# A change to a kernel

A Trainium2 kernel in raw Bass. Each change is traced through the code before it is run; then its result is given, and at the end why.

## The inputs

From the reference program:

~~~python
kernel_name = 'mk_gnn_preln_d4_gnn_r32_31c411'
~~~

The reference program's inputs, by name, type and shape:

~~~text
x: float32 [256, 512]
src: int32 [8192]
dst: int32 [8192]
edge_attr_20: float32 [8192, 20]
edge_attr_3: float32 [8192, 3]
edge_attr_64: float32 [8192, 64]
edge_type_8: int32 [8192]
edge_weight: float32 [8192]
L0_gnn_W: float32 [512, 512]
L0_gnn_b: float32 [512]
L1_gnn_W: float32 [512, 512]
L1_gnn_a_src: float32 [8, 64]
L1_gnn_a_dst: float32 [8, 64]
L1_gnn_et_emb: float32 [8, 8]
L1_gnn_ln_gamma: float32 [512]
L1_gnn_ln_beta: float32 [512]
L2_gnn_W_in2f_s: float32 [128, 128]
L2_gnn_W_in2f_v: float32 [128, 128]
L2_gnn_Wf1: float32 [20, 128]
L2_gnn_bf1: float32 [128]
L2_gnn_Wf2: float32 [128, 768]
L2_gnn_bf2: float32 [768]
L2_gnn_W1_s: float32 [256, 128]
L2_gnn_W1_v: float32 [256, 128]
L2_gnn_W2_s: float32 [128, 128]
L2_gnn_W2_v: float32 [128, 128]
L3_gnn_W1: float32 [1088, 512]
L3_gnn_b1: float32 [512]
L3_gnn_W2: float32 [512, 512]
L3_gnn_b2: float32 [512]
L3_gnn_W3: float32 [1024, 512]
L3_gnn_b3: float32 [512]
L3_gnn_W4: float32 [512, 512]
L3_gnn_b4: float32 [512]
L3_gnn_gamma: float32 [512]
L3_gnn_beta: float32 [512]
~~~

## The kernel

This version passes the check below. Parts that the changes do not touch are left out, as marked.

~~~python
from contextlib import ExitStack
import numpy as np
import concourse.bass as bass
from concourse import mybir
F32 = mybir.dt.float32
F32R = mybir.dt.float32r
BF16 = mybir.dt.bfloat16
I32 = mybir.dt.int32
U8 = mybir.dt.uint8
ALU = mybir.AluOpType
ACT = mybir.ActivationFunctionType
AX = mybir.AxisListType.X
P = 128
N = 256
NH = N // P
E = 8192
C = 512
KC = C // P
T = E // P
G = 4
GE = G * P
NG = T // G
HD = 8
F = 128
RBF = 20
LN_EPS = 1e-5
# ... lines 27 to 29 left out
BANK = 512
CE = 1024
NCH = E // CE
DIGIT = 8
NDIG = 32 // DIGIT
NQ = 16
QT = 16
NB = T // QT
PART = 32
KP = 10
FILTER_A = (0, 2, 5, 8, 11, 14, 17, 20, 22)
FILTER_R = (22, 24, 26, 28, 30, 32, 34, 37, 40)
def gnn_stack(nc, d, out, layers=4):
    with ExitStack() as ctx:
        sems = {}
        def sem(name):
            if name not in sems:
                sems[name] = ctx.enter_context(nc.semaphore(name))
            return sems[name]
        def sb(name, shape, dt=F32):
            return ctx.enter_context(nc.sbuf_tensor(name, shape, dt))
        def under(name, words, dt=BF16):
            with nc.sbuf_tensor(name, [P, words * (2 if dt == BF16 else 1)], dt) as t:
                return t
        PS = ctx.enter_context(nc.psum_tensor("PS", [P, 8 * BANK], F32))
        def bank(k, n=1):
            return PS[:, k * BANK:(k + n) * BANK]
# ... lines 57 to 65 left out
        rows8 = nc.dram_tensor("rows8", (2, E), U8, kind="Internal").ap()
        ew = sb("ew", [P, T])
        X = sb("X", [P, NH, C])
        Hn = sb("Hn", [P, NH, C])
        WN = sb("WN", [P, KC, C])
        LW = sb("LW", [P, 8, C])
        V = sb("V", [P, 4, C])
        U = sb("U", [P, 3584])
# ... lines 74 to 77 left out
        l2_table = nc.dram_tensor("l2_filter_w", (T, P, C), F32, kind="Internal").ap()
# ... lines 79 to 81 left out
        ST = sb("ST", [P, 2, NH, GE], F32R)
        DT_16 = under("DT_16", 2 * NH * GE)
        DT = sb("DT", [P, 2, NH, GE], F32R)
        EN_16 = under("EN_16", 2 * G * N)
        EN = sb("EN", [P, 2, G, N], F32R)
        TAB_16 = under("TAB_16", 4 * NH * C)
        TAB = sb("TAB", [P, 2, 2, NH, C], F32R)
        MSG_16 = under("MSG_16", 4 * 1024)
        MSG = sb("MSG", [P, 2, 2, 1024], F32R)
        HT_16 = under("HT_16", 4 * KC * GE)
        HT = sb("HT", [P, 2, 2, KC, GE], F32R)
# ... lines 93 to 98 left out
        WEA = sb("WEA", [P, 2, C], F32R)
        EA_32 = under("EA_32", 2 * GE, F32)
        EA = sb("EA", [P, 2, GE], F32R)
        EB_16 = under("EB_16", 2 * GE)
        EB = sb("EB", [P, 2, GE], F32R)
        ones = sb("ones", [P, P], F32R)
        L = sb("L", [P, T, HD])
        NT = sb("NT", [P, 2 * NH, 3, HD], BF16)
        MX = sb("MX", [P, NH, 3, HD], BF16)
# ... lines 108 to 111 left out
        EMB = sb("EMB", [P, 3, HD], BF16)
# ... lines 113 to 116 left out
        fT = EA_32[0:RBF].rearrange("p (b e) -> p b e", b=2)
        raw_f = MSG_16[:].bitcast(F32)[:, 0:2 * C].rearrange("p (a b) -> p a b", a=2)
        Wf1 = sb("Wf1", [RBF, F])
        bf1 = sb("bf1", [P, 1])
# ... lines 121 to 125 left out
        def u(off, *shape):
            n = int(np.prod(shape))
            a = U[:, off:off + n]
            if len(shape) == 2:
                a = a.rearrange("p (a b) -> p a b", a=shape[0])
            if len(shape) == 3:
                a = a.rearrange("p (a b c) -> p a b c", a=shape[0], b=shape[1])
            return a
        f = lambda ap: ap.bitcast(F32)
        def flat(t):
            names = "abcd"[:len(t.shape) - 1]
            return t[:].rearrange(f"p {' '.join(names)} -> p ({' '.join(names)})")
# ... lines 138 to 166 left out
        l2_w = [WN[:, k].rearrange("p (a b) -> p a b", a=4) for k in range(4)]
        soft = [TAB_16[:].bitcast(F32)[:, 3072 + k * C:3072 + (k + 1) * C] for k in range(2)]
        UA = [u(0, 2, C), u(1024, 2, C)]
        l3_buf = {"a": [u(m * GE, GE) for m in range(G)], "b": [u(2048 + k * C, C) for k in range(2)]}
        l2_agg = u(0, NH, 8, F)
        aggT = WN[:].rearrange("p a b -> p (a b)").rearrange("p (a b) -> p a b", a=8)
        SV = u(2048, 4, N)
# ... lines 174 to 176 left out
        r_y, r_v, r_sq = u(3090, T), u(3090 + T, T), u(3090 + 2 * T, T, 3)
        uppers = lambda k: NQ if k else NQ // 2
        def filter_hid(g):
            if g < KP:
                return [EN[:, g % 2, 2 * k:2 * k + 2].rearrange("p a b -> p (a b)") for k in range(2)]
            return [HT[:, g % 2, k, 0] for k in range(2)]
        def filter_bank(t):
            return bank(3 + t % 2) if t < KP * G else bank(6)
        def filter_stage(t):
            if t < KP * G:
                return WN[:, t % 4], f"filter_out{t % 4}", t // 4
            n = t - KP * G
            return u(2304 + n % 2 * C, C), f"filter_late{n % 2}", n // 2
        def loop_tile(t):
            n = (t - 1) // 2
            return KP * G + n if t > 0 and t % 2 and n < T - KP * G else None
        def loop_group(t):
            g = KP + (t + 4) // 8
            return g if t % 8 == 4 and g < NG else None
        RSQRT = ("n0", "r2", "deg", "n1", "n1o", "n2", "n3", "n3o")
        NORMS = ("n0", "n1", "n2", "n3")
        TURNS = ("n0", "n1", "n2", "n3", "n3a", "n3u")
        LAG = 5
        def l3_tile(g, m):
            n = g * G + m - LAG
            if isinstance(g, int) and not 0 <= n < T:
                return None
            return n, (m - LAG) % G
        def l3_units(g, steps, a):
            for m in range(steps):
                if a:
                    yield "a", g * G + m, m
                if l3_tile(g, m) is not None:
                    yield ("b",) + l3_tile(g, m)
        def l3_bank(kind, n, j):
            if kind == "a":
                return bank(j)
            return bank(j) if isinstance(n, int) and n >= T - G else bank(4 + j % 2)
        def l3_scratch(kind, n, j):
            if kind == "a" or isinstance(n, int) and n >= T - G:
                return l3_buf["a"][j]
            return l3_buf["b"][j % 2]
        class Chain:
            def __init__(self, eng, name):
                self.eng, self.sem, self.n = eng, sem(name), 0
            def __call__(self, ins):
                self.n += 1
                ins.then_inc(self.sem, 1)
                self.eng.wait_ge(self.sem, self.n)
        def load(eng, dst, src, name):
            eng.dma_start(dst, src).then_inc(sem("in_" + name), 16)
        def row(ap):
            return ap.partition_broadcast(P)
        @block.sync
        def _(sp):
# ... lines 232 to 261 left out
            def rbf(g):
                if g >= 2:
                    sp.wait_ge(sem("f_h_ps"), g - 1)
                sp.dma_start(fT[:, g % 2], d["ea20T"][:, g * GE:(g + 1) * GE]).then_inc(sem(f"in_rbf{g % 2}"), 16)
            def filter_store(t):
                stage, name, _ = filter_stage(t)
                sp.wait_ge(sem("f_ev"), t + 1)
                sp.dma_start(l2_table[t], stage).then_inc(sem(name), 16)
            sp.wait_ge(sem("rows8"), 16)
# ... lines 271 to 277 left out
                def types(i, b, wait):
                    c = i * 2 + b
                    if wait:
                        sp.wait_ge(sem("l1a_onehots"), c - 1)
                    sp.dma_start(typ[:, b], d["type_rows"][:, bass.ds(c * CE, CE)]).then_inc(sem(f"in_type{b}"), 16)
# ... lines 283 to 305 left out
            if layers > 2:
                def filter_load(t):
                    if t >= 4:
                        sp.wait_ge(sem("l2_msg"), t - 3)
                    else:
                        sp.wait_ge(sem(f"filter_out{t}"), 16 * KP)
                    if t >= KP * G:
                        _, name, k = filter_stage(t)
                        sp.wait_ge(sem(name), 16 * (k + 1))
                    sp.dma_start(WN[:, t % 4], l2_table[t]).then_inc(sem(f"in_filter{t % 4}"), 16)
# ... lines 316 to 335 left out
                def feats(g, wait):
                    if wait:
                        sp.wait_ge(sem("l3_ea"), g)
                    for r in range(2):
                        sp.dma_start(ea_raw[64 * r:64 * r + 64, :],
                                     d["ea64T"][:, bass.ds(g * GE, GE)]).then_inc(sem("in_ea"), 16)
# ... lines 342 to 352 left out
        def _(pool):
# ... lines 354 to 361 left out
            def onehot_T(dst, row_, b, g):
                for h in range(NH):
                    last = pool.tensor_scalar(dst[:, b, h], row_[:, g * GE:(g + 1) * GE], node_col[:, h:h + 1], None,
                                              ALU.is_equal)
                return last
            def filter_low(g):
                hi, lo = filter_hid(g)
                pool.wait_ge(sem("f_hi"), g + 1)
                pool.tensor_tensor(lo, soft[g % 2], f(hi), ALU.subtract).then_inc(sem("f_lo"), 1)
            if layers > 2:
                pool.wait_ge(sem("f_split_hi"), 1)
# ... lines 373 to 378 left out
                def sources(g, b, wait):
                    if wait:
                        pool.wait_ge(sem("l1_hs_ps"), g * G - G)
                    onehot_T(ST, src_row, b, g).then_inc(sem("l1_st"), 1)
# ... lines 383 to 387 left out
            if layers > 2:
                def both_ends(g, b, wait):
                    if wait:
                        pool.wait_ge(sem("l2_g_ps"), g * G - G)
                    onehot_T(DT, dst_row, b, g).then_inc(sem("l2_onehots"), 1)
                    if wait:
                        pool.wait_ge(sem("l2_scat"), g * G - G)
                    else:
                        pool.wait_ge(sem("l1_scat"), T - G + b * G)
                    for j in range(G):
                        t = g * G + j
                        last = pool.tensor_scalar(EN[:, b, j], node_row[:], src_col[:, t:t + 1], None, ALU.is_equal)
                    last.then_inc(sem("l2_en"), 1)
                for g in range(NG):
# ... lines 402 to 404 left out
                    elif g % 2 == 0 and g and KP + g // 2 < NG:
                        filter_low(KP + g // 2)
            if layers > 3:
                pool.wait_ge(sem("l1a_ps"), NCH)
                pool.memset(f(EB[:]), 1.0).then_inc(sem("l3_eb"), 1)
        @block.scalar
        def _(act):
            chain = Chain(act, "act_chain")
            act.preload_act_table_set("natural_log_exp_and_others")
            def rsqrt_guess(tag, v, y):
                act.wait_ge(sem("rsqrt_v"), RSQRT.index(tag) + 1)
                chain(act.activation(y, v, ACT.Ln))
                act.activation(y, y, ACT.Exp, scale=-0.5).then_inc(sem("rsqrt_y"), 1)
            def norm(tag):
                rsqrt_guess(tag, rs[:, 0], rs[:, 1])
            def transposed(tag, k0, dst):
                for q in range(2):
                    act.wait_ge(sem("turned_ps"), 2 * TURNS.index(tag) + q + 1)
                    act.activation(dst[:, 2 * q:2 * q + 2, :].rearrange("p a b -> p (a b)"), bank(k0 + q),
                                   ACT.Copy).then_inc(sem("turned"), 1)
            act.wait_ge(sem("in_idx_runs"), 16)
            act.activation(idx_bytes[:], idx_runs, ACT.Copy).then_inc(sem("idx_bytes"), 1)
            def sources(t0, t1):
                fl = lambda a: a.rearrange("p a b -> p (a b)")
                for t in range(t0, t1, G):
                    for j in range(t, t + G):
                        last = act.activation(fl(SN16[1][:, j:j + 1]), node_row16[:], ACT.Square,
                                              bias=src_neg[:, T // 2 + j:T // 2 + j + 1])
                    chain(last)
                    act.activation(fl(SN16[1][:, t:t + G]), fl(SN16[1][:, t:t + G]), ACT.Relu, bias=1.0,
                                   scale=-1.0).then_inc(sem("l0_sources"), 1)
            norm("n0")
# ... lines 437 to 440 left out
            if layers > 2:
                rsqrt_guess("r2", r_v, r_y)
            sources(3 * G, T // 2)
            rsqrt_guess("deg", rs[:, 0], rs[:, 1])
            if layers > 2:
                act.wait_ge(sem("in_l2_filter"), 48)
                act.wait_ge(sem("fills"), 3)
                act.activation(WF2[:, 0], raw_f[:, 0], ACT.Copy)
                act.activation(BF2[0:1], raw_f[0:1, 1], ACT.Copy)
                act.activation(BF2[32:33], raw_f[32:33, 1], ACT.Copy).then_inc(sem("f_split_hi"), 1)
            def filter_soft(g):
                hi, _ = filter_hid(g)
                act.wait_ge(sem("f_h_ps"), g + 1)
                if g >= 2:
                    act.wait_ge(sem("f_lo"), g - 1)
                act.activation(soft[g % 2], bank(7), ACT.Softplus, bias=bf1[:, 0:1]).then_inc(sem("f_y"), 1)
                act.wait_ge(sem("f_y"), g + 1)
                if g >= 2:
                    act.wait_ge(sem("f_w_ps"), (g - 1) * G)
                act.activation(soft[g % 2], soft[g % 2], ACT.Identity, bias=mlog2[:, 0:1]).then_inc(sem("f_ssp"), 1)
                act.wait_ge(sem("f_ssp"), g + 1)
                act.activation(hi, soft[g % 2], ACT.Copy).then_inc(sem("f_hi"), 1)
            def filter_evict(t):
                stage, name, k = filter_stage(t)
                act.wait_ge(sem("f_w_ps"), t + 1)
                if k:
                    act.wait_ge(sem(name), 16 * k)
                act.activation(stage, filter_bank(t), ACT.Copy, scale=ew[:, t:t + 1]).then_inc(sem("f_ev"), 1)
            if layers > 1:
                norm("n1")
                transposed("n1", 3, hT)
                act.wait_ge(sem("l1_h_ps"), 1)
                for h in range(NH):
                    act.activation(TAB[:, 0, 0, h], bank(5 + h), ACT.Copy).then_inc(sem("l1_tab_hi"), 1)
                if layers > 2:
                    act.preload_act_table_set("softplus")
                    act.wait_ge(sem("in_l2_weights"), 80)
                    act.wait_ge(sem("in_ew"), 16)
                    filter_soft(0)
                    filter_soft(1)
                    for t in range(KP * G):
                        filter_evict(t)
                        if t % G == G - 1 and t // G + 2 < KP:
                            filter_soft(t // G + 2)
                    act.preload_act_table_set("natural_log_exp_and_others")
                act.wait_ge(sem("l1_shift"), 1)
                act.activation(L[:], L[:], ACT.Exp).then_inc(sem("l1_p"), 1)
                def onehots_E(g, b, free):
                    if free:
                        act.wait_ge(sem("l1_scat"), g * G - G)
                    act.activation(EN[:, b].rearrange("p a b -> p (a b)"),
                                   EN16[:, bass.ds(g * G, G)].rearrange("p a b -> p (a b)"),
                                   ACT.Copy).then_inc(sem("l1_en"), 1)
                def tile(t, q, free):
                    act.wait_ge(sem("l1_msg"), t + 1)
                    if free:
                        act.wait_ge(sem("l1_scat"), t - 1)
                    act.activation(MSG[:, q, 0, 0:C], l1_m[:, q], ACT.Copy).then_inc(sem("l1_hi"), 1)
                def group(i, b, first, last):
                    g = i * 2 + b
                    for j in range(G):
                        tile(g * G + j, j % 2, not (first and b == 0 and j < 2))
                        if j == 1 and not (last and b == 1):
                            onehots_E(g + 1, 1 - b, not (first and b == 0))
                act.wait_ge(sem("l1_mg_ps"), 1)
                onehots_E(0, 0, False)
# ... lines 507 to 514 left out
            if layers > 2:
# ... lines 516 to 521 left out
                for k in range(NH):
                    act.wait_ge(sem("l2_tab_ps"), k + 1)
                    act.activation(TAB[:, 0, 0, k], bank(5 + k), ACT.Copy,
                                   scale=float(1.0 / np.sqrt(F))).then_inc(sem("l2_tab"), 1)
                def high(t, q, free):
                    act.wait_ge(sem("l2_msg"), t + 1)
                    act.wait_ge(sem("l2_outer"), t + 1)
                    if free:
                        act.wait_ge(sem("l2_scat"), t - 1)
                    act.activation(MSG[:, q, 0], l2_m[:, q, 0:8].rearrange("p a b -> p (a b)"),
                                   ACT.Copy).then_inc(sem("l2_hi"), 1)
                def outer(t, q, free):
                    act.wait_ge(sem("l2_sW"), t + 1)
                    if free:
                        act.wait_ge(sem("l2_lo"), t - 1)
                    for k in range(3):
                        last = act.activation(l2_m[:, q, 2 + k], l2_m[:, q, 8], ACT.Copy,
                                              scale=Yv[:, bass.ds(t, 1), k])
                    last.then_inc(sem("l2_outer"), 1)
                def group(i, b, first, last):
                    g = i * 2 + b
                    for j in range(G):
                        t = g * G + j
                        start = first and b == 0
                        outer(t, j % 2, not (start and j < 2))
                        high(t, j % 2, not (start and j < 2))
                        if loop_group(t - 1) is not None:
                            filter_soft(loop_group(t - 1))
                        if loop_tile(t - 1) is not None:
                            filter_evict(loop_tile(t - 1))
                filter_soft(KP)
                group(0, 0, True, False)
                group(0, 1, False, False)
                for i in range(1, NG // 2 - 1):
                    group(i, 0, False, False)
                    group(i, 1, False, False)
                group(NG // 2 - 1, 0, False, False)
                group(NG // 2 - 1, 1, False, True)
                act.wait_ge(sem("l2_aggT_ps"), 1)
                for k in (0, 3):
                    act.activation(aggT[:, 2 * k:2 * k + 2].rearrange("p a b -> p (a b)"), bank(4 + k),
                                   ACT.Copy).then_inc(sem("l2_aggT_act"), 1)
                act.wait_ge(sem("l2_S_ps"), 1)
                act.wait_ge(sem("filter_late1"), 16 * (T - KP * G) // 2)
                act.activation(s2[:, 0], bank(4)[:, 0:N], ACT.Softplus).then_inc(sem("l2_S_ln"), 1)
                act.preload_act_table_set("natural_log_exp_and_others")
            if layers > 3:
# ... lines 569 to 571 left out
                for w in range(2):
                    act.wait_ge(sem("l3_tab_ps"), w + 1)
                    for h in range(NH):
                        act.activation(TAB[:, w, 0, h], bank((5, 1)[w] + h), ACT.Copy).then_inc(sem("l3_tab_hi"), 1)
                def activated(kind, n, j, p):
                    y = l3_scratch(kind, n, j)
                    if kind == "a":
                        act.wait_ge(sem("l3a_ps"), n + 1)
                        hi, x = HT[:, p, 0, j], bank(j)
                        if n >= 2 * G:
                            act.wait_ge(sem("l3b_ps"), n - j - G)
                    else:
                        act.wait_ge(sem("l3b_x"), n + 1)
                        hi, x = MSG[:, j // 2, 0, j % 2 * C:(j % 2 + 1) * C], y
# ... lines 586 to 591 left out
                def body(g, p, steps=G, a=True):
                    for kind, n, j in l3_units(g, steps, a):
                        activated(kind, n, j, p)
# ... lines 595 to 607 left out
        def _(pe):
            def transpose_nodes(tag, src, k0):
                pe.wait_ge(sem("h_ready"), NORMS.index(tag) + 1)
                for k in range(KC):
                    for h in range(NH):
                        o = bank(k0 + k // 2)[:, (k % 2) * N + h * P:(k % 2) * N + h * P + P]
                        m = pe.transpose(o, src[:, h, k * P:(k + 1) * P], ident[:])
                    if k % 2:
                        m.then_inc(sem("turned_ps"), 1)
            def node_mm(k0, xT, w, nk=KC, w0=0, start=True, stop=True):
                for h in range(NH):
                    for k in range(nk):
                        m = pe.matmul(bank(k0 + h), xT[:, k, h * P:(h + 1) * P], w[:, w0 + k, :],
                                      start=start and k == 0, stop=stop and k == nk - 1)
                return m
            def both(o, lhsT, hi, lo, start, stop, skip=False):
                pe.matmul(o, lhsT, hi, start=start, stop=False, skip_group_check=skip)
                return pe.matmul(o, lhsT, lo, start=False, stop=stop, skip_group_check=skip)
# ... lines 626 to 639 left out
            pe.wait_ge(sem("l0_adj"), 1)
            for h in range(NH):
                for k in range(NH):
                    m = pe.matmul(bank(2)[:, h:h + 1], adjT[:, k, h * P:(h + 1) * P], one_col[:, 0:1],
                                  start=k == 0, stop=k == NH - 1)
            m.then_inc(sem("l0_deg"), 1)
            pe.wait_ge(sem("l0_hW"), 1)
            for h in range(NH):
                for k in range(NH):
                    m = pe.matmul(bank(h), adjT[:, k, h * P:(h + 1) * P], hW[:, k, :], start=k == 0, stop=k == NH - 1)
            m.then_inc(sem("l0_ps"), 1)
            def filter_hidden(g):
                pe.wait_ge(sem(f"in_rbf{g % 2}"), 16 * (g // 2 + 1))
                if g:
                    pe.wait_ge(sem("f_y"), g)
                pe.matmul(bank(7), Wf1[:], fT[:, g % 2], start=True, stop=True).then_inc(sem("f_h_ps"), 1)
            def filter_tile(t):
                g, j = divmod(t, G)
                hi, lo = filter_hid(g)
                if j == 0:
                    pe.wait_ge(sem("f_lo"), g + 1)
                if t >= KP * G:
                    pe.wait_ge(sem("f_ev"), t)
                elif t >= 2:
                    pe.wait_ge(sem("f_ev"), t - 1)
                o, e = filter_bank(t), slice(j * P, (j + 1) * P)
                pe.matmul(o, hi[:, e], WF2[:, 0], start=True, stop=False)
                pe.matmul(o, hi[:, e], WF2[:, 1], start=False, stop=False)
                pe.matmul(o, lo[:, e], WF2[:, 0], start=False, stop=False)
                pe.matmul(o, ones[:], BF2[:], start=False, stop=True).then_inc(sem("f_w_ps"), 1)
            def filter_tiles(t0, t1):
                for t in range(t0, t1):
                    filter_tile(t)
                    if t % G == G - 1 and t // G + 2 < KP:
                        filter_hidden(t // G + 2)
            if layers > 1:
                transpose_nodes("n1", Hn, 3)
                pe.wait_ge(sem("turned"), 2 * TURNS.index("n1") + 2)
                pe.wait_ge(sem("in_L1_W"), 16)
# ... lines 679 to 683 left out
                def spot(k, t):
                    return bank(k)[:, t * PART:t * PART + 3 * HD]
# ... lines 686 to 704 left out
                def sums(k):
                    nq = uppers(k)
                    for b in range(NB):
                        pe.wait_ge(sem("l1b_digits"), k * NB + b + 1)
                        for t in range(b * QT, (b + 1) * QT):
                            for h in range(NH):
                                m = pe.matmul(bank(h)[:, 0:nq * HD], EN16[:, t, h * P:(h + 1) * P],
                                              digits[:, 0:nq, t * HD:(t + 1) * HD], start=t == 0, stop=t == T - 1)
                        m.then_inc(sem("l1b_sum"), 1)
                def to_edges(out, table):
                    for t in range(T):
                        for h in range(NH):
                            m = pe.matmul(out(t), DT16[h][:, t * P:(t + 1) * P], table[:, h], start=h == 0, stop=h == 1)
                    return m
# ... lines 719 to 729 left out
                filter_tiles(FILTER_R[7], FILTER_R[8])
                def gather(t, b, j, free):
                    if free:
                        pe.wait_ge(sem("l1_msg"), t - 1)
                    for h in range(NH):
                        m = both(bank(4 + j % 2), ST[:, b, h, j * P:(j + 1) * P], TAB[:, 0, 0, h], TAB[:, 0, 1, h],
                                 h == 0, h == 1)
                    m.then_inc(sem("l1_hs_ps"), 1)
                pe.wait_ge(sem("f_ev"), KP * G)
                pe.wait_ge(sem("l1_p"), 1)
                pe.wait_ge(sem("l1_st"), 1)
                gather(0, 0, 0, False)
                pe.wait_ge(sem("l1_p24"), 1)
                for t in range(T):
# ... lines 744 to 747 left out
                def scatter(t, g, b, j, start, stop):
                    pe.wait_ge(sem("l1_lo"), t + 1)
                    if j == 0:
                        pe.wait_ge(sem("l1_en"), g + 1)
                    for h in range(NH):
                        m = both(bank(h), EN[:, b, j, h * P:(h + 1) * P], MSG[:, j % 2, 0, 0:C],
                                 MSG[:, j % 2, 1, 0:C], start, stop)
                    m.then_inc(sem("l1_scat"), 1)
                def group(i, b, first, last):
                    g = i * 2 + b
                    for j in range(G):
                        t = g * G + j
                        begin = first and b == 0
                        if j < G - 1:
                            gather(t + 1, b, j + 1, not (begin and j == 0))
                        elif not (last and b == 1):
                            pe.wait_ge(sem("l1_st"), g + 2)
                            gather(t + 1, 1 - b, 0, True)
                        if not (begin and j == 0):
                            scatter(t - 1, g if j else g - 1, b if j else 1 - b, (j - 1) % G, begin and j == 1, False)
                group(0, 0, True, False)
                group(0, 1, False, False)
# ... lines 770 to 774 left out
                scatter(T - 1, NG - 1, 1, G - 1, False, True)
            if layers > 2:
                pe.wait_ge(sem("h_ready"), NORMS.index("n2") + 1)
                for h in range(NH):
                    for k in range(4):
                        src = Hn[:, h, 0:F] if k == 0 else Hn[:, h, F + k - 1:C:3]
                        m = pe.transpose(bank(3 + h)[:, k * P:(k + 1) * P], src, ident[:])
                    m.then_inc(sem("turned_ps"), 1)
                pe.wait_ge(sem("in_l2_weights"), 80)
                for h in range(NH):
                    pe.wait_ge(sem("turned"), 2 * TURNS.index("n2") + h + 1)
                    for k in range(4):
                        m = pe.matmul(bank(5 + h)[:, k * F:(k + 1) * F], hT[:, k, h * P:(h + 1) * P],
                                      Win[:, min(k, 1)], start=True, stop=True)
                    m.then_inc(sem("l2_tab_ps"), 1)
                def gather(t, b, j, free):
                    if free:
                        pe.wait_ge(sem("l2_msg"), t - 1)
                    for h in range(NH):
                        m = both(bank(4 + j % 2), DT[:, b, h, j * P:(j + 1) * P], TAB[:, 0, 0, h], TAB[:, 0, 1, h],
                                 h == 0, h == 1)
                    m.then_inc(sem("l2_g_ps"), 1)
                def scatter(t, g, b, j, start, stop):
                    pe.wait_ge(sem("l2_lo"), t + 1)
                    if j == 0:
                        pe.wait_ge(sem("l2_en"), g + 1)
                    for h in range(NH):
                        for c in range(2):
                            m = both(bank(2 * h + c), EN[:, b, j, h * P:(h + 1) * P],
                                     MSG[:, j % 2, 0, c * C:(c + 1) * C], MSG[:, j % 2, 1, c * C:(c + 1) * C],
                                     start, stop)
                    m.then_inc(sem("l2_scat"), 1)
                def group(i, b, first, last):
                    g = i * 2 + b
                    begin = first and b == 0
                    for j in range(G):
                        t = g * G + j
                        if j < G - 1:
                            gather(t + 1, b, j + 1, not (begin and j == 0))
                        elif not (last and b == 1):
                            pe.wait_ge(sem("l2_onehots"), g + 2)
                            gather(t + 1, 1 - b, 0, True)
                        if not (begin and j == 0):
                            scatter(t - 1, g if j else g - 1, b if j else 1 - b, (j - 1) % G, begin and j == 1, False)
                        if loop_group(t) is not None:
                            filter_hidden(loop_group(t))
                        if loop_tile(t) is not None:
                            filter_tile(loop_tile(t))
                filter_hidden(KP)
                pe.wait_ge(sem("l2_ready"), 1)
                pe.wait_ge(sem("l2_onehots"), 1)
                gather(0, 0, 0, False)
                group(0, 0, True, False)
                group(0, 1, False, False)
                for i in range(1, NG // 2 - 1):
                    group(i, 0, False, False)
                    group(i, 1, False, False)
                group(NG // 2 - 1, 0, False, False)
                group(NG // 2 - 1, 1, False, True)
                scatter(T - 1, NG - 1, 1, G - 1, False, True)
                for h in range(NH):
                    pe.wait_ge(sem("l2_agg"), h + 1)
                    for k in range(8):
                        m = pe.transpose(bank(4 + k // 2)[:, (k % 2) * N + h * P:(k % 2) * N + h * P + P],
                                         l2_agg[:, h, k], ident[:])
                m.then_inc(sem("l2_aggT_ps"), 1)
                pe.wait_ge(sem("l2_aggT_act"), 1)
# ... lines 842 to 854 left out
                for h in range(NH):
                    for k in range(4):
                        m = pe.matmul(bank(h)[:, k * F:(k + 1) * F], SV[:, k, h * P:(h + 1) * P],
                                      W2sv[:, min(k, 1)], start=True, stop=True)
                m.then_inc(sem("l2_ps"), 1)
            if layers > 3:
# ... lines 861 to 865 left out
                def edge_in(g, b, m):
                    n = g * G + m
                    if m == 0:
                        pe.wait_ge(sem("l3_onehots"), g + 1)
                    if not (isinstance(n, int) and n < G):
                        pe.wait_ge(sem("l3a_y"), n + 1 - G)
                    s = slice(m * P, (m + 1) * P)
                    for w, oh in enumerate((ST, DT)):
                        for h in range(NH):
                            for part in range(2):
                                pe.matmul(bank(m), TAB[:, w, part, h, s], oh[:, b, h], start=w + h + part == 0,
                                          stop=False)
                    pe.matmul(bank(m), WEA[:, 0, s], EA[:, b], start=False, stop=False)
# ... lines 879 to 892 left out
                def scatter(n, b, j):
                    pe.wait_ge(sem("l3b_lo"), n + 1)
                    first, last = isinstance(n, int) and n == 0, isinstance(n, int) and n == T - 1
                    for h in range(NH):
                        s = slice(j % 2 * C, (j % 2 + 1) * C)
                        m = both(bank(6 + h), EN[:, b, j, h * P:(h + 1) * P], MSG[:, j // 2, 0, s],
                                 MSG[:, j // 2, 1, s], first, last)
                    m.then_inc(sem("l3_scat"), 1)
# ... lines 901 to 926 left out
                def transpose_any(tag, src, k0):
                    for k in range(KC):
                        for h in range(NH):
                            o = bank(k0 + k // 2)[:, (k % 2) * N + h * P:(k % 2) * N + h * P + P]
                            m = pe.transpose(o, src[:, h, k * P:(k + 1) * P], ident[:])
                        if k % 2:
                            m.then_inc(sem("turned_ps"), 1)
# ... lines 934 to 953 left out
        def _(dve):
            chain = Chain(dve, "dve_chain")
            tt, ts, stt, cp = dve.tensor_tensor, dve.tensor_scalar, dve.scalar_tensor_tensor, dve.tensor_copy
            def split(hi, lo, src):
                chain(cp(hi, src))
                return tt(lo, src, f(hi), ALU.subtract)
            def newton(y, v, t):
                chain(tt(t, y, y, ALU.mult))
                chain(tt(t, t, v, ALU.mult))
                chain(ts(t, t, -0.5, 1.5, ALU.mult, ALU.add))
                chain(tt(y, y, t, ALU.mult))
            def moments(tag, src, counted=False):
                if not counted:
                    for h in range(NH):
                        last = dve.bn_stats(stats[:, h], src[:, h])
                    chain(last)
                for h in range(NH):
                    last = dve.bn_aggr(mv[:, h], stats[:, h])
                chain(last)
                ts(rs[:, 0], mv[:, :, 1], LN_EPS, None, ALU.add).then_inc(sem("rsqrt_v"), 1)
                dve.wait_ge(sem("rsqrt_y"), RSQRT.index(tag) + 1)
                newton(rs[:, 1], rs[:, 0], rs[:, 2])
            def relu_norm(tag):
                moments(tag, X)
                for h in range(NH):
                    last = ts(Hn[:, h], X[:, h], mv[:, h, 0:1], rs[:, 1, h:h + 1], ALU.subtract, ALU.mult)
                chain(last)
                ts(Hn[:], Hn[:], 0.0, None, ALU.max).then_inc(sem("h_ready"), 1)
            def affine_norm(tag, src, gamma, beta, counted=False):
                moments(tag, src, counted)
                for h in range(NH):
                    last = stt(src[:, h], src[:, h], mv[:, h, 0:1], gamma, ALU.subtract, ALU.mult)
                chain(last)
                for h in range(NH):
                    last = stt(src[:, h], src[:, h], rs[:, 1, h:h + 1], beta, ALU.mult, ALU.add)
                chain(last)
                return tt(X[:], X[:], src, ALU.add)
            def onehot_T(dst, row_, b, g):
                for h in range(NH):
                    last = ts(dst[:, b, h], row_[:, bass.ds(g * GE, GE)], node_col[:, h:h + 1], None, ALU.is_equal)
                return last
            def onehot_E(col, b, g, tiles=range(G)):
                for j in tiles:
                    last = ts(EN[:, b, j], node_row[:], col[:, bass.ds(g * G + j, 1)], None, ALU.is_equal)
                return last
# ... lines 999 to 1010 left out
            def onehots0(i):
                for t in range(i * 2 * G, (i + 1) * 2 * G):
                    for dst, col, s in ((EN16[:, t], dst_col, t), (SN16[0][:, t], src_col, t),
                                        (EN16[:, t + T // 2], dst_col, t + T // 2)):
                        last = ts(dst, node_row16[:], col[:, s:s + 1], None, ALU.is_equal)
                last.then_inc(sem("l0_onehots"), 1)
# ... lines 1017 to 1049 left out
            def targets(h):
                for c in range(E // 2048):
                    e = slice(c * 2048, (c + 1) * 2048)
                    ts(DT16[h][:, e], dst_row[:, e], node_col[:, h:h + 1], None, ALU.is_equal)
# ... lines 1054 to 1063 left out
            if layers > 1:
# ... lines 1065 to 1082 left out
                def split3(dst, src, rest):
                    chain(cp(dst(0), src))
                    chain(tt(rest, src, dst(0), ALU.subtract))
                    chain(cp(dst(1), rest))
                    chain(tt(rest, rest, dst(1), ALU.subtract))
                    return cp(dst(2), rest)
# ... lines 1089 to 1093 left out
                def onehots1(i, b, wait):
                    c = i * 2 + b
                    if wait:
                        dve.wait_ge(sem("l1a_ps"), c - 1)
                    for h in range(NH):
                        ts(ST16[:, b, h], src_row[:, bass.ds(c * CE, CE)], node_col[:, h:h + 1], None, ALU.is_equal)
                    dve.wait_ge(sem(f"in_type{b}"), i * 16 + 16)
                    ts(T8[0:HD, b], typ[:, b], node_col[0:HD, 0:1], None, ALU.is_equal).then_inc(sem("l1a_onehots"), 1)
                def logits(c):
                    dve.wait_ge(sem("l1a_ps"), c + 1)
                    a = bank(c % 3).rearrange("p (s t w) -> p s t w", s=2, w=PART)[:, :, :, 0:3 * HD].rearrange(
                        "p s t (w h) -> p s t h w", w=3)
                    e = slice(c * (CE // P), (c + 1) * (CE // P))
                    dve.tensor_reduce(L[:, e], a[:, 0], AX, ALU.add)
                    dve.tensor_reduce(l1_em[:, e], a[:, 1], AX, ALU.add).then_inc(sem("l1a_red"), 1)
# ... lines 1109 to 1123 left out
                def halves(k):
                    s = 32 - DIGIT * (k + 1)
                    ts(di[k % 2], vi, s, 2 ** DIGIT - 1, ALU.logical_shift_right, ALU.bitwise_and)
                    ts(gi, vi, s + 4, NQ - 1, ALU.logical_shift_right, ALU.bitwise_and)
                    chain(ts(wi, vi, s, NQ - 1, ALU.logical_shift_right, ALU.bitwise_and))
                    cp(fl(g16), gi)
                    chain(ts(wi, wi, 27, 1 << 23, ALU.logical_shift_left, ALU.bitwise_or))
                def columns(k):
                    for q in range(uppers(k)):
                        last = ts(masks[q // 8][:, q % 8], fl(g16), float(q), None, ALU.is_equal)
                    chain(last)
# ... lines 1135 to 1187 left out
                def message(t, b, j, wait):
                    q = j % 2
                    dve.wait_ge(sem("l1_hs_ps"), t + 1)
                    if wait:
                        dve.wait_ge(sem("l1_lo"), t - 1)
                    p = L[:, bass.ds(t, 1)].rearrange("p a b -> p (a b)").unsqueeze(2).to_broadcast([P, HD, C // HD])
                    tt(l1_m[:, q].rearrange("p (a b) -> p a b", a=HD), bank(4 + q).rearrange("p (a b) -> p a b", a=HD),
                       p, ALU.mult).then_inc(sem("l1_msg"), 1)
                def low(t, q):
                    dve.wait_ge(sem("l1_hi"), t + 1)
                    tt(MSG[:, q, 1, 0:C], l1_m[:, q], f(MSG[:, q, 0, 0:C]), ALU.subtract).then_inc(sem("l1_lo"), 1)
                def group(i, b, first, last):
                    g = i * 2 + b
                    begin = first and b == 0
                    for j in range(G):
                        t = g * G + j
                        message(t, b, j, not (begin and j < 2))
                        if not (begin and j == 0):
                            low(t - 1, (j - 1) % 2)
                group(0, 0, True, False)
# ... lines 1208 to 1224 left out
                chain(last)
                chain(tt(l1_t, l1_t, Hn[:], ALU.add))
                dve.wait_ge(sem("in_l1_affine"), 32)
                affine_norm("n1o", l1_t, V[:, 1], V[:, 2]).then_inc(sem("x_done"), 1)
                dve.wait_ge(sem("x_done"), 2)
                ts(rs[:, 3], rs[:, 0], 0.0, None, ALU.mult).then_inc(sem("l1_out"), 1)
            if layers > 2:
                relu_norm("n2")
                for h in range(NH):
                    dve.wait_ge(sem("l2_tab"), h + 1)
                    last = stt(TAB[:, 0, 1, h], bank(5 + h), float(1.0 / np.sqrt(F)), f(TAB[:, 0, 0, h]),
                               ALU.mult, ALU.subtract)
                last.then_inc(sem("l2_ready"), 1)
                def message(t, q, wait):
                    m, w = l2_m[:, q], l2_w[t % 4]
                    x = bank(4 + q).rearrange("p (a b) -> p a b", a=4)
                    y = Yv[:, bass.ds(t, 1), :].rearrange("p a b -> p (a b)")
                    dve.wait_ge(sem("l2_g_ps"), t + 1)
                    if wait:
                        dve.wait_ge(sem("l2_lo"), t - 1)
                    ts(m[:, 1], x[:, 1], y[:, 0:1], None, ALU.mult).then_inc(sem("l2_dot"), 1)
                    dve.wait_ge(sem(f"in_filter{t % 4}"), 16 * (t // 4 + 1))
                    tt(m[:, 0:9:8], x[:, 0:1].to_broadcast([P, 2, F]), w[:, 0:3:2], ALU.mult).then_inc(sem("l2_sW"), 1)
                    dve.wait_ge(sem("l2_dot"), t * 3 + 1)
                    stt(m[:, 1], x[:, 2], y[:, 1:2], m[:, 1], ALU.mult, ALU.add).then_inc(sem("l2_dot"), 1)
                    tt(m[:, 5:8], x[:, 1:4], w[:, 3:4].to_broadcast([P, 3, F]), ALU.mult)
                    dve.wait_ge(sem("l2_dot"), t * 3 + 2)
                    stt(m[:, 1], x[:, 3], y[:, 2:3], m[:, 1], ALU.mult, ALU.add).then_inc(sem("l2_dot"), 1)
                    dve.wait_ge(sem("l2_dot"), t * 3 + 3)
                    tt(m[:, 1], m[:, 1], w[:, 1], ALU.mult).then_inc(sem("l2_msg"), 1)
                def low(t, q):
                    dve.wait_ge(sem("l2_hi"), t + 1)
                    tt(MSG[:, q, 1], l2_m[:, q, 0:8].rearrange("p a b -> p (a b)"), f(MSG[:, q, 0]),
                       ALU.subtract).then_inc(sem("l2_lo"), 1)
                def group(i, b, first, last):
                    g = i * 2 + b
                    begin = first and b == 0
                    for j in range(G):
                        t = g * G + j
                        message(t, j % 2, not (begin and j < 2))
                        if not (begin and j == 0):
                            low(t - 1, (j - 1) % 2)
                group(0, 0, True, False)
# ... lines 1268 to 1283 left out
                dve.wait_ge(sem("l2_V_ps"), 1)
                dve.wait_ge(sem("filter_late0"), 16 * (T - KP * G) // 2)
                dve.wait_ge(sem("filter_late1"), 16 * (T - KP * G) // 2)
                for k in range(3):
                    cp(SV[:, 1 + k], bank(5 + k)[:, 0:N])
# ... lines 1289 to 1300 left out
            if layers > 3:
# ... lines 1302 to 1311 left out
                def features(g, b):
                    dve.wait_ge(sem("in_ea"), g * 32 + 32)
                    cp(EA[:, b], ea_raw).then_inc(sem("l3_ea_hi"), 1)
                    dve.wait_ge(sem("l3_ea_hi"), g + 1)
                    tt(EA[64:P, b], ea_raw[64:P], f(EA[64:P, b]), ALU.subtract)
                    cp(EB[0:64, b], ea_raw[0:64]).then_inc(sem("l3_ea"), 1)
                def onehots(g, b, wait):
                    if wait:
                        dve.wait_ge(sem("l3a_ps"), g * G - G)
                    features(g, b)
                    onehot_T(ST, src_row, b, g)
                def onehots_D(g, b):
                    onehot_T(DT, dst_row, b, g).then_inc(sem("l3_onehots"), 1)
                def onehots_E(g, b, wait):
                    if wait:
                        dve.wait_ge(sem("l3_scat"), g * G - G)
                    onehot_E(dst_col, b, g).then_inc(sem("l3_en"), 1)
# ... lines 1329 to 1337 left out
                def low(kind, n, j, p):
                    if kind == "a":
                        hi, lo = HT[:, p, 0, j], HT[:, p, 1, j]
                    else:
                        c = slice(j % 2 * C, (j % 2 + 1) * C)
                        hi, lo = MSG[:, j // 2, 0, c], MSG[:, j // 2, 1, c]
                    dve.wait_ge(sem(f"l3{kind}_hi"), n + 1)
                    dve.wait_ge(sem(f"l3{kind}_y"), n + 1)
                    tt(lo, l3_scratch(kind, n, j), f(hi), ALU.subtract).then_inc(sem(f"l3{kind}_lo"), 1)
                def biased(n, j):
                    dve.wait_ge(sem("l3b_ps"), n + 1)
                    tt(l3_scratch("b", n, j), l3_bank("b", n, j), B2[:], ALU.add).then_inc(sem("l3b_x"), 1)
# ... lines 1350 to 1380 left out
                for h in range(NH):
                    tt(Hn[:, h], Hn[:, h], V[:, 1], ALU.add)
                def bias(h):
                    dve.wait_ge(sem("l3_u_ps"), h + 1)
                    tt(UA[0][:, h], bank(4 + h), V[:, 0], ALU.add).then_inc(sem("l3_u_x"), 1)
                def turned_u(h):
                    dve.wait_ge(sem("turned_ps"), 2 * TURNS.index("n3u") + h + 1)
                    cp(hT[:, :, h * P:(h + 1) * P], bank(h).rearrange("p (a b) -> p a b", a=KC)).then_inc(sem("turned"), 1)
# ... lines 1389 to 1398 left out
_INS = {
# ... lines 1400 to 1434 left out
def kernel(**inputs):
# ... lines 1436 to 1440 left out
    for name, layout in _INS.items():
        a = np.ascontiguousarray(layout(given))
        arrays["in_" + name] = a
        aps[name] = nc.dram_tensor("in_" + name, a.shape, mybir.dt.from_np(a.dtype), kind="ExternalInput").ap()
    out = nc.dram_tensor("out_x", (P, NH, C), F32, kind="ExternalOutput").ap()
# ... lines 1446 to 1449 left out
~~~

## The check

Each version is built for the chip and then run in the instruction-level simulator with its race detector on. The run must end, and the outputs must be finite and agree with the reference within bounds. A version can fail by a data race, a semaphore race, a deadlock, NaN or inf, wrong values, a read of memory that it has not written, or a refusal by the build. The simulator fills memory that was never written with NaN and refuses most reads of bytes that still belong to an earlier tile.

## Change 1, to the kernel above

~~~diff
--- before.py
+++ after.py
@@ -193,6 +193,10 @@
         def loop_group(t):
             g = KP + (t + 4) // 8
             return g if t % 8 == 4 and g < NG else None
+        def l2_bank(t):
+            return bank((4, 5, 7)[t % 3])
+        def hidden_bank(g):
+            return bank(7) if g < KP else bank(6)
         RSQRT = ("n0", "r2", "deg", "n1", "n1o", "n2", "n3", "n3o")
         NORMS = ("n0", "n1", "n2", "n3")
         TURNS = ("n0", "n1", "n2", "n3", "n3a", "n3u")
@@ -453,7 +457,7 @@
                 act.wait_ge(sem("f_h_ps"), g + 1)
                 if g >= 2:
                     act.wait_ge(sem("f_lo"), g - 1)
-                act.activation(soft[g % 2], bank(7), ACT.Softplus, bias=bf1[:, 0:1]).then_inc(sem("f_y"), 1)
+                act.activation(soft[g % 2], hidden_bank(g), ACT.Softplus, bias=bf1[:, 0:1]).then_inc(sem("f_y"), 1)
                 act.wait_ge(sem("f_y"), g + 1)
                 if g >= 2:
                     act.wait_ge(sem("f_w_ps"), (g - 1) * G)
@@ -545,8 +549,8 @@
                         start = first and b == 0
                         outer(t, j % 2, not (start and j < 2))
                         high(t, j % 2, not (start and j < 2))
-                        if loop_group(t - 1) is not None:
-                            filter_soft(loop_group(t - 1))
+                        if loop_group(t) is not None:
+                            filter_soft(loop_group(t))
                         if loop_tile(t - 1) is not None:
                             filter_evict(loop_tile(t - 1))
                 filter_soft(KP)
@@ -652,7 +656,9 @@
                 pe.wait_ge(sem(f"in_rbf{g % 2}"), 16 * (g // 2 + 1))
                 if g:
                     pe.wait_ge(sem("f_y"), g)
-                pe.matmul(bank(7), Wf1[:], fT[:, g % 2], start=True, stop=True).then_inc(sem("f_h_ps"), 1)
+                if g > KP:
+                    pe.wait_ge(sem("f_ev"), loop_tile(8 * (g - KP) - 5) + 1)
+                pe.matmul(hidden_bank(g), Wf1[:], fT[:, g % 2], start=True, stop=True).then_inc(sem("f_h_ps"), 1)
             def filter_tile(t):
                 g, j = divmod(t, G)
                 hi, lo = filter_hid(g)
@@ -660,6 +666,7 @@
                     pe.wait_ge(sem("f_lo"), g + 1)
                 if t >= KP * G:
                     pe.wait_ge(sem("f_ev"), t)
+                    pe.wait_ge(sem("f_y"), min(NG, KP + 1 + (2 * (t - KP * G) + 5) // 8))
                 elif t >= 2:
                     pe.wait_ge(sem("f_ev"), t - 1)
                 o, e = filter_bank(t), slice(j * P, (j + 1) * P)
@@ -787,11 +794,14 @@
                         m = pe.matmul(bank(5 + h)[:, k * F:(k + 1) * F], hT[:, k, h * P:(h + 1) * P],
                                       Win[:, min(k, 1)], start=True, stop=True)
                     m.then_inc(sem("l2_tab_ps"), 1)
-                def gather(t, b, j, free):
-                    if free:
-                        pe.wait_ge(sem("l2_msg"), t - 1)
+                def gather(t):
+                    b, j = t // G % 2, t % G
+                    if j == 0:
+                        pe.wait_ge(sem("l2_onehots"), t // G + 1)
+                    if t >= 3:
+                        pe.wait_ge(sem("l2_msg"), t - 2)
                     for h in range(NH):
-                        m = both(bank(4 + j % 2), DT[:, b, h, j * P:(j + 1) * P], TAB[:, 0, 0, h], TAB[:, 0, 1, h],
+                        m = both(l2_bank(t), DT[:, b, h, j * P:(j + 1) * P], TAB[:, 0, 0, h], TAB[:, 0, 1, h],
                                  h == 0, h == 1)
                     m.then_inc(sem("l2_g_ps"), 1)
                 def scatter(t, g, b, j, start, stop):
@@ -809,21 +819,18 @@
                     begin = first and b == 0
                     for j in range(G):
                         t = g * G + j
-                        if j < G - 1:
-                            gather(t + 1, b, j + 1, not (begin and j == 0))
-                        elif not (last and b == 1):
-                            pe.wait_ge(sem("l2_onehots"), g + 2)
-                            gather(t + 1, 1 - b, 0, True)
+                        if t + 2 < T:
+                            gather(t + 2)
                         if not (begin and j == 0):
                             scatter(t - 1, g if j else g - 1, b if j else 1 - b, (j - 1) % G, begin and j == 1, False)
                         if loop_group(t) is not None:
                             filter_hidden(loop_group(t))
                         if loop_tile(t) is not None:
                             filter_tile(loop_tile(t))
+                pe.wait_ge(sem("l2_ready"), 1)
+                gather(0)
+                gather(1)
                 filter_hidden(KP)
-                pe.wait_ge(sem("l2_ready"), 1)
-                pe.wait_ge(sem("l2_onehots"), 1)
-                gather(0, 0, 0, False)
                 group(0, 0, True, False)
                 group(0, 1, False, False)
                 for i in range(1, NG // 2 - 1):
@@ -1237,7 +1244,7 @@
                 last.then_inc(sem("l2_ready"), 1)
                 def message(t, q, wait):
                     m, w = l2_m[:, q], l2_w[t % 4]
-                    x = bank(4 + q).rearrange("p (a b) -> p a b", a=4)
+                    x = l2_bank(t).rearrange("p (a b) -> p a b", a=4)
                     y = Yv[:, bass.ds(t, 1), :].rearrange("p a b -> p (a b)")
                     dve.wait_ge(sem("l2_g_ps"), t + 1)
                     if wait:
~~~

### Trace

Step 1. The diff, in order.
- New helpers: `l2_bank(t)` cycles banks 4, 5, 7. `hidden_bank(g)` is bank 7 for g < 10 and bank 6 from g = 10.
- ACT `filter_soft`: Softplus reads `hidden_bank(g)` and still increments `f_y`.
- ACT layer-2 `group`: `filter_soft` is keyed on `loop_group(t)` instead of `loop_group(t - 1)`. `filter_evict(loop_tile(t - 1))` still follows it.
- PE `filter_hidden`: for g > 10 a new wait on `f_ev`, and the output goes to `hidden_bank(g)`.
- PE `filter_tile`: for t >= 40 a new wait on `f_y`.
- PE `gather`: slots from t, wait on `l2_onehots` at each group start, wait `l2_msg >= t - 2` from t = 3, three banks.
- PE `group`: gathers t + 2 instead of t + 1. The preamble is `l2_ready`, gather 0, gather 1, `filter_hidden(KP)`.
- DVE `message`: reads `l2_bank(t)`.

Step 2. The loop maps, with T = 64, G = 4, KP = 10, NG = 16. `loop_tile(t)` gives 40 at t = 1, 41 at t = 3, 42 at t = 5, up to 63 at t = 47, and None at even t. `loop_group(t)` gives 11 at t = 4, 12 at t = 12, 13 at 20, 14 at 28, 15 at 36. At t = 44 the value 16 is not below NG, so it is None.

Step 3. Gather banks. Gather 3 reuses bank 4 and waits `l2_msg >= 1`, so message 0 is done. Gather 4 (bank 5) waits for 2, gather 5 (bank 7) for 3, and the last, gather 63 (bank 4), for 61, which covers message 60 in bank 4. The last PSUM reads in a message are the products into `m[:, 5:8]` and the `x[:, 3]` `stt`. The `l2_msg` instruction follows both on DVE, a strict FIFO queue per the Trainium skill's TensorE page, and waits for the third `l2_dot`. Writer and reader use the same helper, so each message sees its own bank.

Step 4. First use of each bank in the preamble. Are banks 5 and 6 free? They held the table matmuls. `l2_ready` is incremented by the final DVE `stt`, which waited for both ACT `l2_tab` copies, and PE waits for it before gather 0. Bank 4 held transposes, and PE already waited for `turned` before the table matmuls. Bank 7 is first written by gather 2, inside trip t = 0. By then PE has run `filter_hidden(10)`, whose `pe.wait_ge(sem("f_y"), g)` asks for 10, so Softplus of group 9 has read bank 7.

Step 5. One-hots. Gather 4 at t = 2 needs `l2_onehots >= 2`. Gather 8 at t = 6 needs 3, and Pool's group 2 first waits `l2_g_ps >= 4`, met by gathers 0 to 3. Its DT increment precedes the EN wait on `l2_scat`. In general gather 4g at trip 4g - 2 needs Pool past group g - 1's EN, that is `l2_scat >= 4g - 8`, which scatter 4g - 9 at trip 4g - 8 supplies. The earlier gather does not itself form a cycle. Lines 402 to 404 of Pool's loop are left out, so the place of the first `filter_low` is not settled here.

Step 6. Sharing of bank 6 by tiles and hidden groups: does a tile overwrite a hidden result before Softplus reads it? Tile 40 waits `f_y >= min(16, 11 + 5 // 8)` = 11, after group 10. Tile 41 gives 11 + 7 // 8 = 11. Tile 42, at t = 5, gives 11 + 9 // 8 = 12, after group 11, which PE issues at t = 4. Tile 63 gives min(16, 11 + 51 // 8) = 16. These counts match the order of `filter_hidden` on PE.

Step 7. The reverse direction: does a hidden group overwrite a tile before eviction? `pe.wait_ge(sem("f_ev"), loop_tile(8 * (g - KP) - 5) + 1)` for g = 11 evaluates `loop_tile(3)` = 41, so it waits for `f_ev >= 42`. For g = 15 it is `loop_tile(35)` = 57, so 58. No argument is None. Data in bank 6 is protected. The remaining question is who supplies 42.

Step 8. The supplier, run on ACT. `f_ev` is incremented by `filter_evict`, whose tile n brings it to n + 1. The 40 early tiles make 40.
- ACT t = 2: `loop_tile(1)` = 40, evicted, `f_ev` = 41.
- ACT t = 3: `loop_tile(2)` is None.
- ACT t = 4: `outer(4)`, `high(4)`, then `if loop_group(t) is not None` is true and runs `filter_soft(11)`. Only afterwards comes `filter_evict(loop_tile(3))`, tile 41, which would make `f_ev` 42.

`filter_soft(11)` starts with `act.wait_ge(sem("f_h_ps"), g + 1)`, that is 12. Groups 0 to 9 give 10 and `filter_hidden(10)` gives 11. The twelfth increment comes from the matmul of `filter_hidden(11)`.

Step 9. The same moment on PE. At t = 3 PE issues `filter_tile(41)`, which waits `f_ev >= 41` (met by ACT at t = 2) and `f_y >= 11` (met by group 10). At t = 4 PE issues gather 6, which needs `l2_msg >= 4`, then scatter 3, which needs `l2_lo >= 4`, then `filter_hidden(11)`. Its matmul sits behind `f_ev >= 42`. So PE waits for ACT's eviction of tile 41, and ACT waits, ahead of that eviction, for PE's hidden matmul. Each engine's stream stops at its own wait.

Step 10. Can either wait be met otherwise? Both semaphores only count up, and no other printed instruction increments `f_ev` or `f_h_ps`. Do the engines truly arrive there? DVE message 4 needs gather 4 and `l2_lo >= 3`, both available. Low 3 needs `l2_hi >= 4`, from ACT t = 3. ACT `high(4)` needs `l2_msg >= 5` and `l2_scat >= 3`. None depends on the two blocked instructions. In the old text `filter_soft(11)` ran at ACT t = 5, one trip after tile 41's eviction, so the changed trip index is what puts it ahead of the eviction.

Step 11. The remaining places. `hi` for group 12 waits `f_w_ps >= 44`, tiles up to 43, issued by PE t = 7, so HT reuse is counted properly. The same inversion would recur at g = 12: PE would wait `f_ev >= loop_tile(11) + 1` = 46, while ACT at t = 12 puts `filter_soft(12)` before the eviction of tile 45. Bank operands are legal: matmul outputs stay within one bank and ACT reads PSUM.

Step 12. Weighing. Banks 4, 5 and 7 are ordered by `l2_msg`, and bank 6 by `f_y` and `f_ev`; no race precedes the stop. The cycle at trip 4 does not depend on timing: PE in `filter_hidden(11)` waits for `f_ev` 42, and ACT in `filter_soft(11)` waits for `f_h_ps` 12. The forecast is a hang in the layer-2 loop, met before any output is written.

Verdict before the run: it deadlocks (chance of passing: 3 in 100).

### Result

The version deadlocked.

~~~text
DeadlockException: Deadlock detected!
simulate(): machine quiescent with 30 timeline(s) still parked — deadlock:
  core 0 I-1268: parked on SemWait { wait: SyncWait { sync_type: semaphore, id: 123, ant_name: Some("f_h_ps"), wait_mode: sem_ge_imm, wait_value: Some(12), wait_reg: None }, receive_overhead_ns: 4 }
  core 0 I-222: parked on SemWait { wait: SyncWait { sync_type: semaphore, id: 123, ant_name: Some("f_h_ps"), wait_mode: sem_ge_imm, wait_value: Some(12), wait_reg: None }, receive_overhead_ns: 0 }
  core 0 I-5220: parked on SemWait { wait: SyncWait { sync_type: semaphore, id: 124, ant_name: Some("f_ev"), wait_mode: sem_ge_imm, wait_value: Some(42), wait_reg: None }, receive_overhead_ns: 29 }
  core 0 I-579: parked on SemWait { wait: SyncWait { sync_type: semaphore, id: 156, ant_name: Some("f_hi"), wait_mode: sem_ge_imm, wait_value: Some(12), wait_reg: None }, receive_overhead_ns: 35 }
[cut]
~~~

## Trying a fix

Steps 8 and 9 found this: `f_ev` 42 is PE's wait in `filter_hidden(11)`, `f_h_ps` 12 ACT's in `filter_soft(11)`, `f_hi` 12 Pool's in `filter_low(11)`. Evicting before the soft group supplies 42 and keeps the earlier `loop_group(t)`; groups 12 to 15 share the cure.

~~~diff
--- before.py
+++ after.py
@@ -550,8 +550,8 @@
                         outer(t, j % 2, not (start and j < 2))
                         high(t, j % 2, not (start and j < 2))
+                        if loop_tile(t - 1) is not None:
+                            filter_evict(loop_tile(t - 1))
                         if loop_group(t) is not None:
                             filter_soft(loop_group(t))
-                        if loop_tile(t - 1) is not None:
-                            filter_evict(loop_tile(t - 1))
                 filter_soft(KP)
                 group(0, 0, True, False)
~~~

At trip 4 ACT evicts tile 41, which PE issued at trip 3, so `f_ev` reaches 42, hidden group 11 runs and `f_h_ps` reaches 12. Tile 42 then gets `f_y` 12 at trip 5. Trips 12, 20, 28 and 36 follow the same order, with 46, 50, 54 and 58 supplied. No bank or count changes. The left-out SP and Pool lines are the remaining risk, a small one, since the failing run passed the preamble. Chance of passing: 91 in 100.

The patched version passed the check.

Steps 8 and 9 found only the waits for `f_ev` 42 and `f_h_ps` 12; the wait for `f_hi` 12 comes from the message, and `pool.wait_ge(sem("f_hi"), g + 1)` places it in `filter_low(11)`. The run confirms that evicting first ends the deadlock; it was the only hunk, so it was tested alone. The patch cures the fault: it reorders two calls on ACT and adds no wait. It gives up no part of the change, since `filter_soft` keeps `loop_group(t)` and the three gather banks stay. No other printed place needs mending. The patched version was not run on a chip.

## Why change 1 failed

The deciding rule comes from the code: each engine runs its waits in program order, so an increment that another engine waits for must not stand behind a wait that only that other engine can release, and only after it has received the increment.

The earlier kernel had no `f_ev` wait in `filter_hidden`, and hidden groups used bank 7, apart from the late tiles' bank 6.

The Trainium skill's page on debugging hangs names an unsatisfiable set of semaphore waits as a cause, so a chip would hang too; not run.

The trace in hindsight. The forecast of a deadlock was right. Steps 8 and 9 decided it, and they hold. Step 5 says that Pool's group 2 "first waits `l2_g_ps >= 4`"; the printed `g * G - G` gives that number, but the call with its `wait` flag stands in left-out lines, so the step rests partly on them. The place of the first `filter_low` in Pool's loop is still not printed, but the patched version ended, so that place makes no cycle with the new preamble.

To carry over. When a change adds a wait on one engine for another engine's increment, as here for an eviction from a shared PSUM bank, or moves a wait ahead of such an increment, run one trip of both streams. Check that the awaited increment does not stand behind a wait that the first engine releases only after its own wait has passed.
